# Four-layer transformer over 16 sequences, with causal and rotary layers

A Trainium2 kernel in raw Bass, and a series of changes to it. Each change is traced through the code, then its result is given.

The kernel takes 64 layer-and-sequence items, four layers of 16 sequences with 256 tokens each, through a software pipeline whose steps work on several sequences at once; `steps` emits the edges of a layer one by one and its middle as a `Fori` loop. TensorE does transposes, and projections, scores and the feed-forward products on operands split into high and low parts, in the eight PSUM banks of `B`. The vector engine takes row maxima, statistics and splits, the scalar engine exponentials and activations, Pool residuals, low parts and `rstd`, and the sync engine the DMAs. The negated maxima are transposed through bank 6, copied to `MT` and sent by DMA into rows 48 and 112 of `QS`, so that the second, transposed score product already has its maximum subtracted. In the pipeline, ordering between engines is by hand-written semaphores, and nearly all awaited values are computed from the sequence index.

## The inputs

The reference program's inputs, by name, type and shape:

~~~text
x: float32 [16, 256, 256]
cond_1024: float32 [16, 256]
L0_cond_wq: float32 [256, 256]
L0_cond_wk: float32 [64, 256]
L0_cond_wv: float32 [64, 256]
L0_cond_wo: float32 [256, 256]
L0_cond_w1: float32 [1024, 256]
L0_cond_b1: float32 [1024]
L0_cond_w2: float32 [256, 1024]
L0_cond_b2: float32 [256]
L0_cond_wc: float32 [1536, 256]
L0_cond_bc: float32 [1536]
L1_cond_Wqkv: float32 [256, 768]
L1_cond_Wproj: float32 [256, 256]
L1_cond_bproj: float32 [256]
L1_cond_W1: float32 [256, 1024]
L1_cond_b1: float32 [1024]
L1_cond_W2: float32 [1024, 256]
L1_cond_b2: float32 [256]
L1_cond_g1: float32 [256]
L1_cond_be1: float32 [256]
L1_cond_g2: float32 [256]
L1_cond_be2: float32 [256]
L1_cond_Wada: float32 [256, 1536]
L1_cond_bada: float32 [1536]
L2_cond_Wqkv: float32 [256, 768]
L2_cond_bqkv: float32 [768]
L2_cond_Wproj: float32 [256, 256]
L2_cond_bproj: float32 [256]
L2_cond_W1: float32 [256, 1024]
L2_cond_b1: float32 [1024]
L2_cond_W2: float32 [1024, 256]
L2_cond_b2: float32 [256]
L2_cond_Wt: float32 [256, 1536]
L2_cond_bt: float32 [1536]
L2_cond_g1: float32 [256]
L2_cond_be1: float32 [256]
L2_cond_g2: float32 [256]
L2_cond_be2: float32 [256]
L3_cond_g1: float32 [256]
L3_cond_g2: float32 [256]
L3_cond_w_qkv: float32 [256, 768]
L3_cond_b_qkv: float32 [768]
L3_cond_w_ao: float32 [256, 256]
L3_cond_b_ao: float32 [256]
L3_cond_w_fc: float32 [256, 2048]
L3_cond_b_fc: float32 [2048]
L3_cond_w_fo: float32 [1024, 256]
L3_cond_b_fo: float32 [256]
L3_cond_w_t1: float32 [256, 512]
L3_cond_b_t1: float32 [512]
L3_cond_w_t2: float32 [256, 1024]
L3_cond_b_t2: float32 [1024]
~~~

## The kernel

This version passes the check below. Parts that the changes do not touch are left out, as marked.

~~~python
import numpy as np
import concourse.bass as bass
from concourse import mybir
from contextlib import ExitStack
F32 = mybir.dt.float32
F32R = mybir.dt.float32r
BF16 = mybir.dt.bfloat16
ALU = mybir.AluOpType
ACT = mybir.ActivationFunctionType
AX = mybir.AxisListType
P = 128
NL = 4
NSEQ = 16
T = 256
D = 256
H = 16
HD = D // H
DFF = 1024
NT = T // P
KD = D // P
NJ = DFF // P
HB = H // 2
STK = 48
ROWS = 64
RING = 4
STACKED = 16 * 6
PRING = 8
NTILE = NL * NSEQ
SCALE = HD ** -0.5
MASKED = -1.0e30
EPS = (1e-5, 1e-5, 1e-5, float(np.finfo(np.float32).eps))
CAUSAL, ROPE = 1, 3
QKV_BIAS = (False, False, True, True)
WQ_COLS = (3 * D, 3 * D, 3 * D, 5 * D)
# ... lines 35 to 38 left out
NVEC = 46
C_S1, C_B1, C_S2, C_B2 = 0, 2, 4, 6
HP = H // 2
HQ = H // 4
S_BANKS = (4, 5) * HP
ST_BANKS = ((0, 7) + (4, 5, 1, 3) * 3 + (4, 5), (4, 5) * 3 + (1, 3) + (4, 5, 1, 3) * 2)
NORM2_AT = 4
CHUNK = 512
RAWS = 2
SPLIT_AT = (12, 13)
def build(nc, a, out):
    ctx = ExitStack()
    with ctx:
        def sb(name, shape, dt=F32):
            return ctx.enter_context(nc.sbuf_tensor(name, shape, dt))
        def sem(name):
            return ctx.enter_context(nc.semaphore(name))
        X = sb("X", [P, NSEQ, NT, D])
        IDENT = sb("IDENT", [P, P])
        IDENTB = sb("IDENTB", [P, P], BF16)
        MASK = sb("MASK", [P, 2, NT, P], BF16)
        ROT = sb("ROT", [P, 2, T])
        VEC = sb("VEC", [P, NL, NVEC])
        COND = sb("COND", [P, NL, 8, NSEQ])
        HALF = sb("HALF", [P, NT])
        WQ = [[sb(f"WQ{p}{x}", [P, KD, max(WQ_COLS[p::2])], F32R) for x in "hl"] for p in range(2)]
        WO = [sb(f"WO{x}", [P, KD, D], F32R) for x in "hl"]
        XQ = sb("XQ", [P, NT, D])
        TOK = sb("TOK", [P, NT, D])
        ST1, ST2 = sb("ST1", [P, NT, 6]), sb("ST2", [P, NT, 6])
        SPARE = sb("SPARE", [P, 1])
        MV1, MV2 = sb("MV1", [P, NT, 2]), sb("MV2", [P, NT, 2])
        RS1, RS2 = sb("RS1", [P, NT]), sb("RS2", [P, NT])
        TV1, TV2 = sb("TV1", [P, NT]), sb("TV2", [P, NT])
        RAW = [sb(f"RAW{i}", [P, CHUNK]) for i in range(RAWS)]
        HF = sb("HF", [P, KD, T])
        H1 = [sb(f"H1{x}", [P, KD, T], F32R) for x in "hl"]
        H2 = [sb(f"H2{x}", [P, KD, T], F32R) for x in "hl"]
        QHL = sb("QHL", [P, 2, KD, T], F32R)
        KHL = sb("KHL", [P, 2, KD, T], F32R)
        QS = sb("QS", [P, HB, T], F32R)
        KS = sb("KS", [P, HB, T], F32R)
        V = sb("V", [P, NT, H, 32])
        NEGM = sb("NEGM", [P, NT, H])
        MT = sb("MT", [HB, 2, T], F32R)
        PR = sb("PR", [P, PRING, NT, T])
        OR = sb("OR", [P, 4, T])
        RZ = sb("RZ", [P, NT, H])
        G = sb("G", [P, RING, T])
        GH = [sb(f"GH{x}", [P, RING, T], F32R) for x in "hl"]
        GA = sb("GA", [P, 2, D])
        GM = sb("GM", [P, 2, D])
        B = ctx.enter_context(nc.psum_tensor("B", [P, 8, 512], F32))
        def bank(n, parts=2):
            return B[:, n, :].rearrange("p (a b) -> p a b", a=parts)
# ... lines 94 to 113 left out
        g_scr = nc.dram_tensor("gate_scratch", [NL - 1, NSEQ, 4, D], F32, kind="Internal").ap()
        def columns(l, what):
            return {"q": WQ_COLS[l], "o": D, "1": W1_COLS[l], "2": D}[what]
# ... lines 117 to 124 left out
        def numbers(l, what):
            return [n for n, c in enumerate(order) if c[0] == l and c[1] == what]
        def by_vector(l, what):
            return what == "1" or what == "q" and l > 0
# ... lines 129 to 154 left out
        with ExitStack() as early:
            def esb(name, shape, dt=F32):
                return early.enter_context(nc.sbuf_tensor(name, shape, dt))
            CW = [esb(f"CW{l}", [P, KD, 6 * D]) for l in range(3)]
            CT1 = X[:, 8:10, :, :].rearrange("p s t d -> p s (t d)")
            CT2 = X[:, 10:14, :, :].rearrange("p (k s) t d -> p k (s t d)", k=KD)
            CT = esb("CT", [P, KD, NSEQ])
            SC = esb("SC", [P, KD, NSEQ])
            SLU = esb("SLU", [P, KD, NSEQ])
            Z3 = esb("Z3", [P, KD, NSEQ])
            U = esb("U", [P, 2, NSEQ])
            U2 = esb("U2", [P, 2, NSEQ])
            flat = PR[:].rearrange("p a b c -> p (a b c)")
            GR = flat[0:NSEQ, 0:12 * D].rearrange("p (l r d) -> p l r d", l=NL - 1, r=4)
            RB = [flat[0:NSEQ, 12 * D:16 * D].rearrange("p (r d) -> p r d", r=4), OR[0:NSEQ], G[0:NSEQ]]
# ... lines 170 to 174 left out
            def _(sp):
                x_in = a["x"].rearrange("s (t p) d -> p s t d", p=P)
                sp.dma_start(CT[:], a["c_t"]).then_inc(sp_cw[0], 16)
                sp.dma_start(VEC[:], a["vec"]).then_inc(sp_cw[0], 16)
                for l in range(3):
                    sp.dma_start(CW[l][:], a[f"cw{l}"].rearrange("(k p) n -> p k n", p=P)).then_inc(sp_cw[l], 16)
                    sp.dma_start(RB[l], a["rows"][l].partition_broadcast(NSEQ)).then_inc(sp_cw[l], 16)
                    if l == 0:
                        sp.dma_start(X[:, 0:8], x_in[:, 0:8]).then_inc(sp_x[0], 16)
                sp.dma_start(CT1, a["cw_t1"].rearrange("(k p) n -> p k n", p=P)).then_inc(sp_cw[ROPE], 16)
                sp.dma_start(CT2, a["cw_t2"].rearrange("(k p) n -> p k n", p=P)).then_inc(sp_cw[ROPE], 16)
                load_raw(sp, numbers(0, "q") + numbers(0, "o"))
                sp.dma_start(IDENT[:], a["ident"]).then_inc(sp_const, 16)
                sp.dma_start(ROT[:], a["rot"]).then_inc(sp_const, 16)
                sp.dma_start(MASK[:], a["mask"]).then_inc(sp_const, 16)
                sp.dma_start(IDENTB[:], a["ident_b"]).then_inc(sp_const, 16)
                sp.wait_ge(vr, 6)
                sp.dma_start(g_scr.rearrange("l s r d -> s l r d"), GR).then_inc(sp_gs, 16)
                sp.wait_ge(pm, NL)
                sp.dma_start(X[:, 8:16], x_in[:, 8:16]).then_inc(sp_x[1], 16)
                sp.wait_ge(sp_gs, 16)
                sp.wait_ge(sp_x[0], 16)
                sp.wait_ge(sp_const, 64)
            @block.gpsimd
            def _(po):
                nc.gpsimd.memset(HALF[:], -0.5).then_inc(po_init, 1)
                nc.gpsimd.memset(QS[:].bitcast(F32), 0.0).then_inc(po_init, 1)
                nc.gpsimd.memset(KS[:].bitcast(F32), 1.0).then_inc(po_init, 1)
                nc.gpsimd.memset(V[:], 0.0).then_inc(po_init, 1)
                split_lo(po, nc.gpsimd.tensor_tensor, po_w, 0, "q")
                split_lo(po, nc.gpsimd.tensor_tensor, po_w, 0, "o")
                po.wait_ge(po_init, 4)
                nc.gpsimd.memset(V[:, :, :, HD:HD + 1], 1.0).then_inc(po_init, 1)
                po.wait_ge(po_init, 5)
            @block.scalar
            def _(ac):
                ac.wait_ge(sp_cw[0], 16 * 4)
                nc.scalar.activation(SC[:], CT[:], ACT.Silu).then_inc(cc, 1)
                for n in numbers(0, "q"):
                    split_hi(ac, n)
                ac.wait_ge(pt, 1)
                for k in range(KD):
                    nc.scalar.activation(SLU[:, k, :], t1tile[:, KD + k, :], ACT.Silu,
                                         bias=VEC[:, ROPE, V_T1 + KD + k:V_T1 + KD + k + 1]).then_inc(ct, 1)
                for n in numbers(0, "o"):
                    split_hi(ac, n)
            @block.tensor
            def _(pe):
                pe.wait_ge(sp_cw[0], 16 * 4)
                pe.wait_ge(cc, 1)
                for l in range(NL):
                    if l > 0:
                        pe.wait_ge(sp_cw[l], 32)
                    if l == ROPE:
                        for f in range(2 * KD):
                            for k in range(KD):
                                last = nc.tensor.matmul(t1tile[:, f, :], CT1[:, k, f * P:(f + 1) * P], CT[:, k, :],
                                                        start=(k == 0), stop=(k == KD - 1))
                        last.then_inc(pt, 1)
                        pe.wait_ge(vz, KD)
                    else:
                        for r, c0 in enumerate((2 * D, 5 * D)):
                            for k in range(KD):
                                last = nc.tensor.matmul(bank(2 + l)[0:NSEQ, r, :], SC[:, k, :], CW[l][:, k, c0:c0 + D],
                                                        start=(k == 0), stop=(k == KD - 1))
                        last.then_inc(pg, 1)
                    w, m = (CT2, Z3) if l == ROPE else (CW[l], SC)
                    for c, c0 in enumerate(starts[l]):
                        for f in range(KD):
                            for k in range(KD):
                                last = nc.tensor.matmul(ctile[l][:, 2 * c + f, :],
                                                        w[:, k, c0 + f * P:c0 + (f + 1) * P], m[:, k, :],
                                                        start=(k == 0), stop=(k == KD - 1))
                    last.then_inc(pm, 1)
            @block.vector
            def _(dv):
# ... lines 251 to 254 left out
                def settle():
                    dv.wait_ge(dv_init, n[0])
                for l in range(NL):
                    if l == ROPE:
                        dv.wait_ge(ct, KD)
                        for k in range(KD):
                            nc.vector.scalar_tensor_tensor(Z3[:, k, :], t1tile[:, k, :], VEC[:, ROPE, V_T1 + k:V_T1 + k + 1],
                                                           SLU[:, k, :], ALU.add, ALU.mult).then_inc(vz, 1)
                    else:
                        dv.wait_ge(pg, 1 + l)
# ... lines 265 to 268 left out
                        for r in range(2):
                            nc.vector.tensor_tensor(GR[:, l, 2 * r + 1, :], GR[:, l, 2 * r, :], RB[l][:, 2 * r + 1, :],
                                                    ALU.mult).then_inc(vr, 1)
                    dv.wait_ge(pm, 1 + l)
                    for half, (sc, sh, g, be, cs, cb) in enumerate(((V_SC1, V_SH1, V_G1, V_BE1, C_S1, C_B1),
# ... lines 274 to 287 left out
        class Step:
            def __init__(self, t, layer):
                fixed = isinstance(t, int)
                self.first = fixed and t == -2
# ... lines 292 to 315 left out
        def seq(s):
            return slice(s, s + 1) if isinstance(s, int) else bass.ds(s, 1)
        def at_least(eng, s, value):
            if not isinstance(value, int) or value > 0:
                eng.wait_ge(s, value)
        def apart(eng):
            eng.nop(nofuse=True)
        def hidden_hi(eng, s, j):
            if s.lm == ROPE:
                eng.wait_ge(dv_gh, NJ * (s.m - NSEQ * ROPE) + j + 1)
            else:
                eng.wait_ge(ac_g, NJ * s.m + j + 1)
        def last_user(banks, h):
            return max((g for g in range(h) if banks[g] == banks[h]), default=None)
        def steps(eng, body):
            t = -2
            for l in range(NL):
                lo = NSEQ * l + 2 + (l in (0, ROPE))
                hi = NSEQ * l + NSEQ - 2
                while t < lo:
                    body(Step(t, None))
                    t += 1
                with eng.Fori(lo, hi) as i:
                    body(Step(i, l))
                t = hi
            while t < NTILE + 2:
                body(Step(t, None))
                t += 1
        block = ctx.enter_context(nc.Block())
        @block.tensor
        def _(pe):
# ... lines 347 to 354 left out
            def cols(w, c):
                return [v[:, :, c:c + P] for v in w]
# ... lines 357 to 360 left out
            def body(s):
                def mask(transposed, n):
                    dst = B[:, n, :].rearrange("p (b c) -> p b c", b=4)[:, 0:4:3, :]
                    return nc.tensor.matmul(dst, IDENTB[:], MASK[:, transposed], start=False, stop=True,
                                            skip_group_check=True)
                def score_pair(p):
                    a_, banks = s.a, S_BANKS
                    if p == 0:
                        at_least(pe, ac_exp, H * s.na)
                        for half in range(2):
                            pe.wait_ge(sp_stk[half], STACKED * (a_ + 1))
                    if p > 0:
                        pe.wait_ge(dv_max, H * a_ + 2 * p)
                    for i in range(NT):
                        for half in range(2):
                            h, b = 2 * p + half, ROWS * half
                            last = nc.tensor.matmul(bank(banks[h])[:, i, :], QS[b:b + STK, p, i * P:(i + 1) * P],
                                                    KS[b:b + STK, p, :], start=(i == 0 or s.la != CAUSAL),
                                                    stop=(s.la != CAUSAL), skip_group_check=(s.la == CAUSAL))
                            if s.la != CAUSAL and i == NT - 1:
                                last.then_inc(pe_s, 1)
                    if s.la == CAUSAL:
                        for h in (2 * p, 2 * p + 1):
                            mask(0, banks[h]).then_inc(pe_s, 1)
                def up(j):
                    m, dst = s.m, bank(3 - j % 2)
# ... lines 387 to 394 left out
                    elif s.lm == ROPE:
                        pe.wait_ge(dv_g, NJ * (m - NSEQ * ROPE) + j - 1)
                    else:
                        pe.wait_ge(ac_g, NJ * m + j - 1)
                    last = project(dst[:, 0, :], cols(W1, j * P), H2)
                    if s.lm == ROPE:
                        last = project(dst[:, 1, :], cols(W1, DFF + j * P), H2)
                    last.then_inc(pe_up, 1)
                def down(j, tiles=range(NT)):
# ... lines 404 to 408 left out
                    hidden_hi(pe, s, j)
                    pe.wait_ge(po_gl, NJ * m + j + 1)
                    for i in tiles:
                        for n, (x, y) in enumerate(((0, 0), (0, 1), (1, 0))):
# ... lines 413 to 415 left out
                    if i == NT - 1:
                        last.then_inc(pe_dn, 1)
                def to_features(dst, src):
                    for f in range(KD):
# ... lines 420 to 430 left out
                def outputs_to_features():
                    pe.wait_ge(dv_on, 2 * s.r + 2)
                    to_features(bank(6), TOK).then_inc(pe_ot2, 1)
                def output_projection():
                    weights(s.lr, "o")
# ... lines 436 to 442 left out
                def norm_1():
                    pe.wait_ge(dv_xn1, s.q + 1)
                    at_least(pe, dv_q, s.nq)
                    at_least(pe, dv_on, 2 * s.r_done)
                    to_features(bank(1), XQ).then_inc(pe_h1, 1)
                def norm_2():
                    at_least(pe, dv_q, s.q_done)
                    if s.a is not None and not rope:
                        pe.wait_ge(ac_exp, H * s.a + 1)
                    pe.wait_ge(dv_xn2, s.r + 1)
                    to_features(bank(0), TOK).then_inc(pe_h2, 1)
                wq, rope = WQ[s.lq % 2], s.lq == ROPE
                scored = s.a is not None
                def query(f):
                    if s.q is None:
                        return
                    if f == 0:
                        weights(s.lq, "q")
                        pe.wait_ge(dv_h1, s.q + 1)
                        pe.wait_ge(po_h1, s.q + 1)
                        if rope:
                            at_least(pe, dv_wo, s.r_done)
                    last = project(bank(1)[:, f, :], cols(wq, f * P), H1)
                    if rope:
                        last = project(bank(0)[:, f, :], cols(wq, 3 * D + f * P), H1)
                    if f == KD - 1:
                        last.then_inc(pe_q, 1)
                def key(f):
                    if s.q is None:
                        return
                    if f == 0:
                        if s.m is not None:
                            if s.lm == ROPE:
                                pe.wait_ge(dv_g, NJ * (s.m - NSEQ * ROPE) + NJ)
                            else:
                                pe.wait_ge(ac_g, NJ * s.m + NJ)
                        at_least(pe, ac_v, s.nq)
                        at_least(pe, dv_k, s.nq)
# ... lines 481 to 483 left out
                    if f == KD - 1:
                        last.then_inc(pe_k, 1)
                def values(i):
                    if s.q is None:
                        return
                    if rope and i == 0:
                        pe.wait_ge(dv_k, s.q + 1)
                    for k in range(KD):
                        last = product(bank(2)[:, i, :], [x[:, k, i * P:(i + 1) * P] for x in H1],
                                       [w[:, k, 2 * D:3 * D] for w in wq], k == 0, k == KD - 1)
                    if i == NT - 1:
                        last.then_inc(pe_v, 1)
                def maxima_to_rows(part):
                    pe.wait_ge(dv_max, H * s.a + HB * (part + 1))
                    if part == 0:
                        at_least(pe, ac_ot, s.r_done)
                        at_least(pe, dv_ot, s.r_done)
                    else:
                        pe.wait_ge(ac_mt, 2 * s.a + 1)
                    for i in range(NT):
                        last = nc.tensor.transpose(B[0:HB, 6, part * T + i * P:part * T + (i + 1) * P],
                                                   NEGM[:, i, HB * part:HB * part + HB], IDENT[:])
                    last.then_inc(pe_mt, 1)
                def transposed_pair(p):
                    a_, banks = s.a, ST_BANKS[rope]
                    if p % HQ == 0:
                        pe.wait_ge(sp_mt[p // HQ], 32 * (a_ + 1))
                    before = last_user(banks, 2 * p + 1)
                    if before is not None:
                        pe.wait_ge(ac_exp, H * a_ + before + 1)
                    for h in (2 * p, 2 * p + 1) if before is None else ():
                        if banks[h] == 0:
                            at_least(pe, dv_wo, s.r_done)
                        elif banks[h] == 7:
                            at_least(pe, dv_dn, s.m_done)
                        elif banks[h] == 1:
                            at_least(pe, dv_q, s.q_done)
                        elif banks[h] == 3:
                            at_least(pe, dv_k, s.q_done)
                    for k in range(NT):
                        for half in range(2):
                            h, b = 2 * p + half, ROWS * half
                            last = nc.tensor.matmul(bank(banks[h])[:, k, :], KS[b:b + ROWS, p, k * P:(k + 1) * P],
                                                    QS[b:b + ROWS, p, :], start=(k == 0 or s.la != CAUSAL),
                                                    stop=(s.la != CAUSAL), skip_group_check=(s.la == CAUSAL))
                            if s.la != CAUSAL and k == NT - 1:
                                last.then_inc(pe_st, 1)
                    if s.la == CAUSAL:
                        for h in (2 * p, 2 * p + 1):
                            mask(1, banks[h]).then_inc(pe_st, 1)
                def outputs(g):
                    a_ = s.a
                    pe.wait_ge(ac_exp, H * a_ + 4 * g + 4)
                    if g == 0:
                        pe.wait_ge(ac_v, a_ + 1)
                        pe.wait_ge(ac_mt, 2 * (a_ + 1))
                    if g == 2:
                        at_least(pe, dv_dn, s.m_done)
                    for k in range(NT):
                        c = slice(k * P if s.la == CAUSAL else 0, T)
                        for j in range(4):
                            h = 4 * g + j
                            last = nc.tensor.matmul(bank(6 + g // 2)[32 * j:32 * j + 32, g % 2, c],
                                                    V[:, k, h, :], PR[:, h % PRING, k, c],
                                                    start=(k == 0), stop=(k == NT - 1))
# ... lines 549 to 553 left out
                def down_if(*js):
                    for j in js:
                        if s.m is not None:
                            down(j)
                def scores_if(p):
                    if scored:
                        score_pair(p)
# ... lines 561 to 578 left out
                down_if(4)
                scores_if(2)
                up_if(7)
                if s.q is not None:
                    norm_1()
                scores_if(3)
                down_if(5, 6)
                scores_if(4)
                down_if(7)
                if scored:
                    maxima_to_rows(0)
                query(0)
                scores_if(5)
                query(1)
                scores_if(6)
                key(0)
                scores_if(7)
                key(1)
                if s.a is not None:
                    if not rope:
# ... lines 599 to 619 left out
        def _(ac):
            def table(function):
                nc.scalar.activation(SPARE[:], HALF[:, 0:1], function).then_inc(ac_table, 1)
            def cond(s, layer, sequence, c):
                return COND[:, layer, c, seq(sequence)]
            def body(s):
# ... lines 626 to 630 left out
                for j in range(NJ) if s.m is not None else ():
                    m = s.m
                    ac.wait_ge(pe_up, NJ * m + j + 1)
                    if j == 0:
                        at_least(ac, dv_k, s.nq)
                    at_least(ac, po_gl, NJ * m + j + 1 - RING)
                    if s.lm == ROPE:
                        nc.scalar.activation(G[:, j % RING, :], bank(3 - j % 2)[:, 1, :], ACT.Silu,
                                             bias=VEC[:, ROPE, V_B1 + NJ + j:V_B1 + NJ + j + 1]).then_inc(ac_g, 1)
                    else:
                        at_least(ac, pe_dn, NJ * m + j + 1 - RING)
# ... lines 642 to 651 left out
                if s.a is not None:
                    a_ = s.a
                    def rows_of_maxima(part):
                        ac.wait_ge(pe_mt, 2 * a_ + part + 1)
                        at_least(ac, sp_mt[part], 32 * s.na)
                        nc.scalar.activation(MT[:, part, :], B[0:HB, 6, part * T:part * T + T],
                                             ACT.Copy).then_inc(ac_mt, 1)
                    table(ACT.Exp)
                    rows_of_maxima(0)
                    for h in range(H):
                        ac.wait_ge(pe_st, H * a_ + h + 1)
                        at_least(ac, pe_pv, 4 * a_ + h // 4 - 1)
                        src = bank(ST_BANKS[s.lq == ROPE][h])
# ... lines 665 to 668 left out
                        else:
                            last = nc.scalar.activation(PR[:, h % PRING, :, :], src, ACT.Exp, scale=SCALE)
                        last.then_inc(ac_exp, 1)
                        if h == 1:
                            rows_of_maxima(1)
# ... lines 674 to 698 left out
            def evacuate(s, half):
                ac.wait_ge(pe_pv, 4 * s.a + 2 * half + 2)
                at_least(ac, pe_ot1, 2 * s.r_done)
                nc.scalar.activation(OR[:, 2 * half:2 * half + 2, :], bank(6 + half), ACT.Copy).then_inc(ac_o, 1)
            def modulate(s, tile, layer, sequence, second, only=None):
                if tile is None:
                    return
# ... lines 706 to 721 left out
        def _(dv):
            def statistics(x, st, mv, s_st, s_mv, n):
                for i in range(NT):
                    last = nc.vector.bn_stats(st[:, i, :], x[i])
                last.then_inc(s_st, 1)
                dv.wait_ge(s_st, n + 1)
                apart(dv)
                for i in range(NT):
                    last = nc.vector.bn_aggr(mv[:, i, :], st[:, i, :])
                last.then_inc(s_mv, 1)
            def normalise(dst, x, mv, rs, s_xn, rms):
                for i in range(NT):
                    if rms:
                        last = nc.vector.tensor_scalar(dst[:, i, :], x[i], rs[:, i:i + 1], None, ALU.mult)
                    else:
                        last = nc.vector.tensor_scalar(dst[:, i, :], x[i], mv[:, i, 0:1], rs[:, i:i + 1],
                                                       ALU.subtract, ALU.mult)
                last.then_inc(s_xn, 1)
            def tokens(sequence):
                return [X[:, seq(sequence), i, :] for i in range(NT)]
            def body(s):
                def maximum(h):
                    a_, src, c = s.a, bank(S_BANKS[h]), HB * (h // HB) + HQ * (h % 2) + h // 2 % HQ
                    dv.wait_ge(pe_s, H * a_ + h + 1)
                    if h == 0:
                        at_least(dv, pe_mt, 2 * s.na)
# ... lines 748 to 751 left out
                    else:
                        last = nc.vector.tensor_reduce(NEGM[:, :, c], src, op=ALU.max, axis=AX.X, negate=True)
                    last.then_inc(dv_max, 1)
                def hidden(j):
                    m = s.m
                    if s.lm == ROPE:
                        dv.wait_ge(ac_g, NJ * m + j + 1)
                        nc.vector.scalar_tensor_tensor(G[:, j % RING, :], bank(3 - j % 2)[:, 0, :],
                                                       VEC[:, ROPE, V_B1 + j:V_B1 + j + 1], G[:, j % RING, :],
                                                       ALU.add, ALU.mult).then_inc(dv_g, 1)
                        dv.wait_ge(dv_g, NJ * (m - NSEQ * ROPE) + j + 1)
                        at_least(dv, pe_dn, NJ * m + j + 1 - RING)
                        nc.vector.tensor_copy(GH[0][:, j % RING, :], G[:, j % RING, :]).then_inc(dv_gh, 1)
                def maxima(p):
                    if s.a is not None:
                        maximum(2 * p)
                        maximum(2 * p + 1)
                def split_1():
                    if s.q is None:
                        return
                    dv.wait_ge(ac_h1, s.q + 1)
                    at_least(dv, pe_v, s.nq)
                    at_least(dv, pe_wo, s.r_done)
                    nc.vector.tensor_copy(H1[0][:], HF[:]).then_inc(dv_h1, 1)
                def normalised_outputs():
                    at_least(dv, pe_h2, s.nr)
                    for i in range(NT):
# ... lines 779 to 782 left out
                        nc.vector.tensor_tensor(TOK[:, i, :].rearrange("p (h d) -> p h d", h=H), heads[:, :, 0:HD],
                                                RZ[:, i, :].unsqueeze(2).to_broadcast([P, H, HD]),
                                                ALU.mult).then_inc(dv_on, 1)
                def outputs_lo():
                    dv.wait_ge(ac_ot, s.r + 1)
# ... lines 788 to 795 left out
                for j in range(NJ):
                    if s.m is not None:
                        hidden(j)
                    if s.r is not None:
                        if j == 1:
                            normalised_outputs()
                        if j == 3:
                            outputs_lo()
                        if j == 4:
                            dv.wait_ge(pe_wo, s.r + 1)
                            multiply(s, bank(0), GA, sp_ga, s.r, s.lr).then_inc(dv_wo, 1)
                    if j >= 4:
                        maxima(j - 4)
                split_1()
                maxima(4)
                maxima(5)
                if s.m is not None:
                    dv.wait_ge(pe_dn, NJ * s.m + NJ)
                    at_least(dv, po_x1, s.r_done)
                    multiply(s, bank(7), GM, sp_gm, s.m, s.lm).then_inc(dv_dn, 1)
                maxima(6)
                def statistics_2():
                    if s.r is not None:
                        dv.wait_ge(po_x1, s.r + 1)
                        statistics(tokens(s.sr), ST2, MV2, dv_st2, dv_mv2, s.r)
                def statistics_1():
                    if s.n is not None:
                        if isinstance(s.n, int) and s.n == 4:
                            dv.wait_ge(sp_x[1], 16)
                        if s.ln > 0:
                            dv.wait_ge(po_x2, s.n - (NSEQ - 1))
                        statistics(tokens(s.sn), ST1, MV1, dv_st1, dv_mv1, s.n)
                def normalise_2():
                    if s.r is not None:
                        dv.wait_ge(po_rs2, s.r + 1)
                        at_least(dv, po_x2, s.m_done)
                        normalise(TOK, tokens(s.sr), MV2, RS2, dv_xn2, s.lr == ROPE)
                def split_q():
                    if s.q is not None:
                        split_qk(s, pe_q, QHL, 1, 0, V_BQ, V_BQR, dv_qh, dv_q, 0)
                def split_k():
                    if s.q is not None:
                        split_qk(s, pe_k, KHL, 3, 2, V_BK, V_BKR, dv_kh, dv_k, 1)
                if s.lq == ROPE:
                    maxima(7)
                    statistics_2()
                    split_q()
                    statistics_1()
                    normalise_2()
                    split_k()
                else:
                    split_q()
                    maxima(7)
                    split_k()
                    statistics_2()
                    statistics_1()
                    normalise_2()
                if s.n is not None:
                    dv.wait_ge(po_rs1, s.n + 1)
                    at_least(dv, pe_h1, s.q_done)
                    normalise(XQ, tokens(s.sn), MV1, RS1, dv_xn1, s.ln == ROPE)
                if s.r is not None:
                    dv.wait_ge(ac_h2, s.r + 1)
                    at_least(dv, pe_up, NJ * s.m_done)
                    nc.vector.tensor_copy(H2[0][:], HF[:]).then_inc(dv_h2, 1)
                if s.conv_q is not None:
                    split_lo(dv, nc.vector.tensor_tensor, dv_w, s.conv_q, "q")
                if s.conv_12 is not None:
                    split_lo(dv, nc.vector.tensor_tensor, dv_w, s.conv_12, "1")
            def multiply(s, src, rows, s_rows, n, layer):
                if layer == ROPE:
                    return nc.vector.tensor_copy(TOK[:], src)
                dv.wait_ge(s_rows, 16 * (n + 1))
                return nc.vector.tensor_tensor(TOK[:], src, rows[:, 0:1, :].to_broadcast([P, NT, D]), ALU.mult)
            def split_qk(s, s_pe, dst, nbank, nswap, vb, vbr, s_hi, s_lo, which):
                dv.wait_ge(s_pe, s.q + 1)
                for half in range(2):
                    at_least(dv, sp_stk[half], STACKED * s.nq)
                if s.lq == ROPE:
                    if s.m is not None:
                        dv.wait_ge(po_gl, NJ * s.m_done)
                    if which == 1:
                        dv.wait_ge(dv_q, s.q + 1)
                    r = s.q - NSEQ * ROPE
                    for c, nb, b in ((0, nbank, vb), (1, nswap, vbr)):
                        for f in range(KD):
                            last = nc.vector.scalar_tensor_tensor(G[:, 2 * c + f, :], bank(nb)[:, f, :],
                                                                  VEC[:, ROPE, b + f:b + f + 1], ROT[:, c, :],
                                                                  ALU.add, ALU.mult)
                    last.then_inc(dv_rot, 1)
                    dv.wait_ge(dv_rot, 2 * r + which + 1)
                    nc.vector.tensor_tensor(G[:, 0:2, :], G[:, 0:2, :], G[:, 2:4, :], ALU.add).then_inc(dv_rot2, 1)
                    dv.wait_ge(dv_rot2, 2 * r + which + 1)
                    nc.vector.tensor_copy(dst[:, 0], G[:, 0:2, :]).then_inc(s_hi, 1)
                    dv.wait_ge(s_hi, s.q + 1)
                    nc.vector.tensor_tensor(dst[:, 1], G[:, 0:2, :], dst[:, 0].bitcast(F32), ALU.subtract).then_inc(s_lo, 1)
                elif QKV_BIAS[s.lq]:
                    for f in range(KD):
                        last = nc.vector.tensor_scalar(dst[:, 0, f, :], bank(nbank)[:, f, :],
                                                       VEC[:, s.lq, vb + f:vb + f + 1], None, ALU.add)
                    last.then_inc(s_hi, 1)
                    dv.wait_ge(s_hi, s.q + 1)
                    for f in range(KD):
                        last = nc.vector.scalar_tensor_tensor(dst[:, 1, f, :], bank(nbank)[:, f, :],
                                                              VEC[:, s.lq, vb + f:vb + f + 1],
                                                              dst[:, 0, f, :].bitcast(F32), ALU.add, ALU.subtract)
                    last.then_inc(s_lo, 1)
                else:
                    nc.vector.tensor_copy(dst[:, 0], bank(nbank)).then_inc(s_hi, 1)
                    dv.wait_ge(s_hi, s.q + 1)
                    nc.vector.tensor_tensor(dst[:, 1], bank(nbank), dst[:, 0].bitcast(F32), ALU.subtract).then_inc(s_lo, 1)
            steps(dv, body)
        @block.gpsimd
        def _(po):
            def rstd(mv, rs, tv, s_mv, s_t, s_rs, n, layer):
                po.wait_ge(s_mv, n + 1)
                if layer == ROPE:
                    nc.gpsimd.tensor_tensor(tv[:], mv[:, :, 0], mv[:, :, 0], ALU.mult).then_inc(s_t, 1)
                    po.wait_ge(s_t, n + 2 * (n - NSEQ * ROPE) + 1)
                    nc.gpsimd.tensor_tensor(tv[:], tv[:], mv[:, :, 1], ALU.add).then_inc(s_t, 1)
                    po.wait_ge(s_t, n + 2 * (n - NSEQ * ROPE) + 2)
                    apart(po)
                    nc.gpsimd.tensor_scalar(tv[:], tv[:], EPS[layer], None, ALU.add).then_inc(s_t, 1)
                    po.wait_ge(s_t, n + 2 * (n - NSEQ * ROPE) + 3)
                else:
                    apart(po)
                    nc.gpsimd.tensor_scalar(tv[:], mv[:, :, 1], EPS[layer], None, ALU.add).then_inc(s_t, 1)
                    po.wait_ge(s_t, n + 1)
                nc.gpsimd.tensor_tensor(rs[:], tv[:], HALF[:], ALU.pow).then_inc(s_rs, 1)
            def bias_rows(layer, n):
                return not (layer == 0 and n == 0)
            def x_of(sequence):
                return X[:, seq(sequence), :, :].rearrange("p a t d -> p (a t) d")
            def residual_1(s):
                x = x_of(s.sr)
                po.wait_ge(dv_xn1, s.r + 1)
                po.wait_ge(sp_ga, 16 * (s.r + 1))
                apart(po)
                nc.gpsimd.tensor_tensor(x, x, GA[:, 1:2, :].to_broadcast([P, NT, D]), ALU.add).then_inc(po_xb1, 1)
                po.wait_ge(po_xb1, s.r + 1)
                po.wait_ge(dv_wo, s.r + 1)
                apart(po)
                nc.gpsimd.tensor_tensor(x, x, TOK[:], ALU.add).then_inc(po_x1, 1)
            def body(s):
                for j in range(NJ):
# ... lines 941 to 947 left out
                if s.m is not None:
                    m, xm = s.m, x_of(s.sm)
                    po.wait_ge(dv_xn2, m + 1)
                    po.wait_ge(sp_gm, 16 * (m + 1))
                    apart(po)
                    nc.gpsimd.tensor_tensor(xm, xm, GM[:, 1:2, :].to_broadcast([P, NT, D]), ALU.add).then_inc(po_xb2, 1)
                    po.wait_ge(po_xb2, m + 1)
                    po.wait_ge(dv_dn, m + 1)
                    apart(po)
                    nc.gpsimd.tensor_tensor(xm, xm, TOK[:], ALU.add).then_inc(po_x2, 1)
                if s.r is not None:
                    rstd(MV2, RS2, TV2, dv_mv2, po_t2, po_rs2, s.r, s.lr)
                if s.n is not None:
                    rstd(MV1, RS1, TV1, dv_mv1, po_t1, po_rs1, s.n, s.ln)
                if s.r is not None:
                    po.wait_ge(ac_h2, s.r + 1)
                    po.wait_ge(dv_h2, s.r + 1)
                    nc.gpsimd.tensor_tensor(H2[1][:], HF[:], H2[0][:].bitcast(F32), ALU.subtract).then_inc(po_h2, 1)
                if s.conv_o is not None:
                    split_lo(po, nc.gpsimd.tensor_tensor, po_w, s.conv_o, "o")
                if s.conv_12 is not None:
                    split_lo(po, nc.gpsimd.tensor_tensor, po_w, s.conv_12, "2")
            def low_1(s):
                if s.q is None:
                    return
                po.wait_ge(dv_h1, s.q + 1)
                nc.gpsimd.tensor_tensor(H1[1][:], HF[:], H1[0][:].bitcast(F32), ALU.subtract).then_inc(po_h1, 1)
            steps(po, body)
        @block.sync
        def _(sp):
            def hold(s, value):
                at_least(sp, s, value)
                apart(sp)
            def rows(dst, layer, sequence, half):
                if layer == ROPE:
                    return dst[:], a["rows_last"][half].partition_broadcast(P)
# ... lines 984 to 989 left out
            def body(s):
                if s.r is not None:
                    hold(dv_wo, s.nr)
                    hold(po_xb1, s.nr)
                    sp.dma_start(*rows(GA, s.lr, s.sr, 0)).then_inc(sp_ga, 16)
                if s.m is not None:
                    hold(dv_dn, s.nm)
                    hold(po_xb2, s.nm)
                    sp.dma_start(*rows(GM, s.lm, s.sm, 1)).then_inc(sp_gm, 16)
                    if s.lm == ROPE and not (isinstance(s.m, int) and s.m == NSEQ * ROPE):
                        store(s, s.m - 1, s.sm - 1)
                if s.a is not None:
                    for part in range(2):
                        hold(ac_mt, 2 * s.a + part + 1)
                        for half in range(2):
                            row = ROWS * half + STK
                            sp.dma_start(QS[row:row + 1, HQ * part:HQ * part + HQ, :].bitcast(F32),
                                         MT[HQ * half:HQ * half + HQ, part, :].bitcast(F32)).then_inc(sp_mt[part], 16)
                loads = s.new_weights(numbers)
                if s.conv_12:
# ... lines 1010 to 1012 left out
                if s.q is not None:
                    for half in range(2):
                        hold(sp_stk[half], STACKED * s.nq)
                    for s_dv, src, dst, ranks in ((dv_q, QHL, QS, (0, 1, 0)), (dv_k, KHL, KS, (0, 0, 1))):
# ... lines 1017 to 1019 left out
                        for half in range(2):
                            for r, x in enumerate(ranks):
                                row = ROWS * half + HD * r
                                sp.dma_start(dst[row:row + HD, :, :].bitcast(F32),
                                             src[:, x, half, :].bitcast(F32)).then_inc(sp_stk[half], 16)
                load_raw(sp, loads[RAWS:])
            steps(sp, body)
# ... lines 1027 to 1031 left out
    def cols(v):
        return np.asarray(v).reshape(-1, P).T
# ... lines 1034 to 1037 left out
    def spread(w):
        return np.repeat(w.T.reshape(D, 4, 1, HD), rep, axis=2).reshape(D, D)
# ... lines 1040 to 1043 left out
    def stacked(q, k, v, *rotated):
        return np.concatenate([q[:, paired], k[:, paired], v, *(w[:, swap][:, paired] for w in rotated)], axis=1)
# ... lines 1046 to 1095 left out
def kernel(**inputs):
# ... lines 1097 to 1100 left out
    aps = {k[3:]: nc.dram_tensor(k, v.shape, mybir.dt.from_np(v.dtype), kind="ExternalInput").ap() for k, v in arrays.items()}
    out = nc.dram_tensor("out", (NSEQ, T, D), F32, kind="ExternalOutput").ap()
# ... lines 1103 to 1105 left out
~~~

## The check

Each version is built for the chip and then run in the instruction-level simulator with its race detector on. The run must end, and the outputs must be finite and agree with the reference within bounds. A version can fail by a data race (a PSUM bank conflict among them), a semaphore race, a deadlock, NaN or inf, wrong values, a read of memory that it has not written, or a refusal by the build. The simulator fills memory that was never written with NaN and refuses most reads of bytes that still belong to an earlier tile.

## Change 1, to the kernel above

~~~diff
--- before.py
+++ after.py
@@ -508,11 +508,11 @@
                     a_, banks = s.a, ST_BANKS[rope]
                     if p % HQ == 0:
                         pe.wait_ge(sp_mt[p // HQ], 32 * (a_ + 1))
-                    before = last_user(banks, 2 * p + 1)
-                    if before is not None:
-                        pe.wait_ge(ac_exp, H * a_ + before + 1)
-                    for h in (2 * p, 2 * p + 1) if before is None else ():
-                        if banks[h] == 0:
+                    for h in (2 * p, 2 * p + 1):
+                        before = last_user(banks, h)
+                        if before is not None:
+                            pe.wait_ge(ac_exp, H * a_ + before + 1)
+                        elif banks[h] == 0:
                             at_least(pe, dv_wo, s.r_done)
                         elif banks[h] == 7:
                             at_least(pe, dv_dn, s.m_done)
~~~

The change has `transposed_pair` look up `last_user` for each head of the pair and wait on `ac_exp`, or else on the first-use semaphore, head by head. Two things are to be checked: whether the waits before each pair's matmuls cover the last `ac_exp` reader of both banks, and whether each bank without an earlier head in `ST_BANKS` is free of its previous contents when first written.

In both layouts of `ST_BANKS` the two heads of a pair take banks (0, 7), (4, 5) or (1, 3), always even head first. So where head 2p+1 has an earlier user g, head 2p has g-1. Without rotation, pair 3 holds heads 6 and 7, whose earlier users are 2 and 3, and the waits are `ac_exp` at 16a+3 and 16a+4. Each exponential raises `ac_exp` once, and the Trainium skill's PSUM page gives the ScalarE queue as strict FIFO, so 16a+4 counts the reads of bank 4 by head 2 and of bank 5 by head 3. The even head's wait is one lower and is met by the same increments, so it can block nothing more.

Pair 0 without rotation has no earlier user: bank 0 waits for `dv_wo` and bank 7 for `dv_dn`, each raised by the `multiply` that reads that bank. Banks 1 and 3 wait for `dv_q` and `dv_k`, raised by `split_qk` after reading them. Banks 4 and 5 match no branch in the old or the new form, so the instructions ahead of their first pair are identical in the two. Every bank is free when written.

Verdict: it passes the check.

Result: the version passed the check.

## Change 2, to the kernel above

~~~diff
--- before.py
+++ after.py
@@ -498,8 +498,6 @@
                     if part == 0:
                         at_least(pe, ac_ot, s.r_done)
                         at_least(pe, dv_ot, s.r_done)
-                    else:
-                        pe.wait_ge(ac_mt, 2 * s.a + 1)
                     for i in range(NT):
                         last = nc.tensor.transpose(B[0:HB, 6, part * T + i * P:part * T + (i + 1) * P],
                                                    NEGM[:, i, HB * part:HB * part + HB], IDENT[:])
~~~

The change removes the wait on `ac_mt` that `maxima_to_rows` made before the transposes of its second part. Two things are to be checked: whether the scalar engine's copy of part 0 from bank 6 into `MT` is ordered before part 1's transposes write that bank, and whether the `ac_ot` and `dv_ot` waits made for part 0 cover bank 6 for part 1 as well.

`rows_of_maxima(0)` reads columns 0 to 255 of bank 6 on partitions 0 to 7 and raises `ac_mt`. Part 1's transposes write columns 256 to 511 of the same bank and partitions. Between the parts, where `s.lm` is not yet `ROPE`, `key(0)` waits for `ac_g` at `NJ * s.m + NJ`, the eighth hidden activation; the scalar engine issues `table(ACT.Exp)` and the copy only after that one. Part 1 itself waits for `dv_max` at 16a+16, whose reductions read banks 4 and 5 and do not follow the copy. The `sp_mt[0]` wait of `transposed_pair(0)` does follow it, but with `s.lq == ROPE` that pair writes banks 4 and 5, which part 1's `dv_max` wait frees from heads 14 and 15, so part 1 stands ahead of it.

The `ac_ot` and `dv_ot` waits of part 0 release the earlier contents of bank 6, and part 1 follows on the same queue, so that place holds.

The copy's read and part 1's writes are therefore unordered on bank 6. The Trainium skill's PSUM page counts this as a collision even at disjoint columns: a data race.

Verdict: it fails with a data race.

Result: the version failed with a data race.

~~~text
PsumBankConflict: PSUM bank conflict (core 0): PE WRITE(B) and the earlier Activation READ(B) both use PSUM bank 6, partitions 0-31, and nothing orders them: the earlier instruction is Activation instruction #2410 and engine PE is only synchronized with Activation instructions through #2408. Two engines may not access one 2048-byte PSUM bank within the same 32-partition quadrant at the same time, reads included and whether or not their bytes overlap (here partitions 0-7 on Activation and 0-7 on PE): the bank is one single-ported RAM per partition and the hardware does not arbitrate. On trn2 the NEFF runs to completion and NRT reports TRAINIUM_NC_ERROR_TYPE_PSUM_COLLISION (NRT_EXEC_COMPLETED_WITH_ERR, code 1004), a colliding read can return corrupted data and a colliding Activation or DVE write is mostly dropped; measured for every pairing of a PE write, an Activation read or write and a DVE read or write in one block, clean across quadrants and across banks. Order the two with a semaphore wait, or put them on different banks. (neuron-cc's scheduler fences such pairs, in a pass concourse does not run; Tile serializes the accesses to each PSUM bank.)
[cut]
~~~

## Change 3, on top of change 1

~~~diff
--- before.py
+++ after.py
@@ -69,7 +69,7 @@
         SPARE = sb("SPARE", [P, 1])
         MV1, MV2 = sb("MV1", [P, NT, 2]), sb("MV2", [P, NT, 2])
         RS1, RS2 = sb("RS1", [P, NT]), sb("RS2", [P, NT])
-        TV1, TV2 = sb("TV1", [P, NT]), sb("TV2", [P, NT])
+        TV = sb("TV", [P, NT])
         RAW = [sb(f"RAW{i}", [P, CHUNK]) for i in range(RAWS)]
         HF = sb("HF", [P, KD, T])
         H1 = [sb(f"H1{x}", [P, KD, T], F32R) for x in "hl"]
@@ -369,8 +369,10 @@
                         at_least(pe, ac_exp, H * s.na)
                         for half in range(2):
                             pe.wait_ge(sp_stk[half], STACKED * (a_ + 1))
-                    if p > 0:
-                        pe.wait_ge(dv_max, H * a_ + 2 * p)
+                    for h in (2 * p, 2 * p + 1):
+                        before = last_user(banks, h)
+                        if before is not None:
+                            pe.wait_ge(dv_max, H * a_ + before + 1)
                     for i in range(NT):
                         for half in range(2):
                             h, b = 2 * p + half, ROWS * half
@@ -498,8 +500,6 @@
                     if part == 0:
                         at_least(pe, ac_ot, s.r_done)
                         at_least(pe, dv_ot, s.r_done)
-                    else:
-                        pe.wait_ge(ac_mt, 2 * s.a + 1)
                     for i in range(NT):
                         last = nc.tensor.transpose(B[0:HB, 6, part * T + i * P:part * T + (i + 1) * P],
                                                    NEGM[:, i, HB * part:HB * part + HB], IDENT[:])
@@ -907,21 +907,21 @@
             steps(dv, body)
         @block.gpsimd
         def _(po):
-            def rstd(mv, rs, tv, s_mv, s_t, s_rs, n, layer):
+            def rstd(mv, rs, s_mv, s_t, s_rs, n, layer):
                 po.wait_ge(s_mv, n + 1)
                 if layer == ROPE:
-                    nc.gpsimd.tensor_tensor(tv[:], mv[:, :, 0], mv[:, :, 0], ALU.mult).then_inc(s_t, 1)
+                    nc.gpsimd.tensor_tensor(TV[:], mv[:, :, 0], mv[:, :, 0], ALU.mult).then_inc(s_t, 1)
                     po.wait_ge(s_t, n + 2 * (n - NSEQ * ROPE) + 1)
-                    nc.gpsimd.tensor_tensor(tv[:], tv[:], mv[:, :, 1], ALU.add).then_inc(s_t, 1)
+                    nc.gpsimd.tensor_tensor(TV[:], TV[:], mv[:, :, 1], ALU.add).then_inc(s_t, 1)
                     po.wait_ge(s_t, n + 2 * (n - NSEQ * ROPE) + 2)
                     apart(po)
-                    nc.gpsimd.tensor_scalar(tv[:], tv[:], EPS[layer], None, ALU.add).then_inc(s_t, 1)
+                    nc.gpsimd.tensor_scalar(TV[:], TV[:], EPS[layer], None, ALU.add).then_inc(s_t, 1)
                     po.wait_ge(s_t, n + 2 * (n - NSEQ * ROPE) + 3)
                 else:
                     apart(po)
-                    nc.gpsimd.tensor_scalar(tv[:], mv[:, :, 1], EPS[layer], None, ALU.add).then_inc(s_t, 1)
+                    nc.gpsimd.tensor_scalar(TV[:], mv[:, :, 1], EPS[layer], None, ALU.add).then_inc(s_t, 1)
                     po.wait_ge(s_t, n + 1)
-                nc.gpsimd.tensor_tensor(rs[:], tv[:], HALF[:], ALU.pow).then_inc(s_rs, 1)
+                nc.gpsimd.tensor_tensor(rs[:], TV[:], HALF[:], ALU.pow).then_inc(s_rs, 1)
             def bias_rows(layer, n):
                 return not (layer == 0 and n == 0)
             def x_of(sequence):
@@ -956,9 +956,9 @@
                     apart(po)
                     nc.gpsimd.tensor_tensor(xm, xm, TOK[:], ALU.add).then_inc(po_x2, 1)
                 if s.r is not None:
-                    rstd(MV2, RS2, TV2, dv_mv2, po_t2, po_rs2, s.r, s.lr)
+                    rstd(MV2, RS2, dv_mv2, po_t2, po_rs2, s.r, s.lr)
                 if s.n is not None:
-                    rstd(MV1, RS1, TV1, dv_mv1, po_t1, po_rs1, s.n, s.ln)
+                    rstd(MV1, RS1, dv_mv1, po_t1, po_rs1, s.n, s.ln)
                 if s.r is not None:
                     po.wait_ge(ac_h2, s.r + 1)
                     po.wait_ge(dv_h2, s.r + 1)
~~~

The change replaces `TV1` and `TV2` by one `TV`, derives `score_pair`'s `dv_max` waits from `last_user`, and removes the `ac_mt` wait in `maxima_to_rows`. Two things are to be checked: whether the `pow` that reads `TV` is ordered before the next `rstd` writes it, and whether the copy of part 0 from bank 6 into `MT` precedes part 1's transposes.

Pool calls `rstd` on `MV2` and then on `MV1`. The first call ends with the `pow` that reads `TV` into `RS2` and raises `po_rs2`. The second opens with a wait for `dv_mv1`, a nop from `apart(po)`, and the `tensor_scalar` that writes `TV`. On the vector engine `statistics_1`, which raises `dv_mv1`, precedes `normalise_2`, which awaits `po_rs2`; so `dv_mv1` can be up before the `pow` is done. Pool's own wait on `po_t2` covers only the instruction before the `pow`. The write of `TV` is unordered after that read: a data race, open from sequence 0 on. By the Trainium skill's GPSIMD page each core finishes its own 16 partitions of one instruction before the next, so a chip would not be harmed here; the check's detector still requires the order.

Part 1's transposes also lose their wait for the `MT` copy of part 0 from bank 6. With `s.lq == ROPE`, pair 0 needs banks 4 and 5, freed by part 1's `dv_max` wait, so `sp_mt[0]` comes too late to order them. Those steps begin at layer 3, long after `TV` is first shared.

Verdict: it fails with a data race.

Result: the version failed with a data race.

~~~text
RaceCondition: Single-core race (core 0)
WRITE(TV) without proper synchronization with prior op READ(TV) which is Pool instruction #33, but this WRITE is only synchronized with Pool instructions through #32.
Prior Instruction I-15556 :  PL TensorTensor wait:S[po_t2]>=1 out=[dt.float32@RS2_set:[[2, 128], [1, 2]]] in=[dt.float32@TV_set:[[2, 128], [1, 2]], dt.float32@HALF_set:[[2, 128], [1, 2]]] op=AluOpType.pow  update:S[po_rs2]++1
Current Instruction I-15559 :  PL TensorScalarPtr out=[dt.float32@TV_set:[[2, 128], [1, 2]]] in=[dt.float32@MV1_set+1:[[4, 128], [2, 2]], 0.00001] op0=AluOpType.add reverse0=False op1=AluOpType.bypass reverse1=False apply_transpose=False is_tensor_scalar_addr=False is_scalar_tensor_tensor=False is_tensor_tensor_scan=False negate_second_output=False  update:S[po_t1]++1
~~~

## Change 4, on top of change 1

~~~diff
--- before.py
+++ after.py
@@ -506,16 +506,13 @@
                     last.then_inc(pe_mt, 1)
                 def transposed_pair(p):
                     a_, banks = s.a, ST_BANKS[rope]
-                    if p % HQ == 0:
-                        pe.wait_ge(sp_mt[p // HQ], 32 * (a_ + 1))
+                    if p == 0:
+                        for half in range(2):
+                            pe.wait_ge(sp_mt[half], 16 * (a_ + 1))
                     for h in (2 * p, 2 * p + 1):
                         before = last_user(banks, h)
                         if before is not None:
                             pe.wait_ge(ac_exp, H * a_ + before + 1)
-                        elif banks[h] == 0:
-                            at_least(pe, dv_wo, s.r_done)
-                        elif banks[h] == 7:
-                            at_least(pe, dv_dn, s.m_done)
                         elif banks[h] == 1:
                             at_least(pe, dv_q, s.q_done)
                         elif banks[h] == 3:
@@ -536,7 +533,7 @@
                     pe.wait_ge(ac_exp, H * a_ + 4 * g + 4)
                     if g == 0:
                         pe.wait_ge(ac_v, a_ + 1)
-                        pe.wait_ge(ac_mt, 2 * (a_ + 1))
+                        pe.wait_ge(ac_mt, a_ + 1)
                     if g == 2:
                         at_least(pe, dv_dn, s.m_done)
                     for k in range(NT):
@@ -585,8 +582,6 @@
                 down_if(5, 6)
                 scores_if(4)
                 down_if(7)
-                if scored:
-                    maxima_to_rows(0)
                 query(0)
                 scores_if(5)
                 query(1)
~~~

The change removes the `maxima_to_rows(0)` call and the `dv_wo` and `dv_dn` waits in `transposed_pair`, and lowers the awaited `sp_mt` and `ac_mt` values. Two things are to be checked: whether the `sp_mt` values awaited mean that all maxima rows have landed in `QS`, and whether `pe_mt` reaches every value that `rows_of_maxima` awaits.

For each part the sync engine issues two copies from `MT` into `QS`, and each adds 16 to `sp_mt[part]`, 32 per sequence. `transposed_pair` now awaits 16(a+1): 16 for sequence 0, half the total, and 32 for sequence 1, which sequence 0 alone supplies. The value no longer means that the rows have landed. This fault, and the lost `dv_wo` and `dv_dn` waits for banks 0 and 7, lie at or behind that wait in `transposed_pair(0)`, and PE does not get past it.

`pe_mt` was raised once by each part. For sequence 0 the scalar engine stops in `rows_of_maxima(0)` at `ac.wait_ge(pe_mt, 2 * a_ + part + 1)`, which asks for 1. Part 0's call is deleted, and part 1 transposes only after `pe.wait_ge(ac_mt, 2 * s.a + 1)`, again 1. `ac_mt` is raised by the very copy that waits for `pe_mt`. The sync engine's `hold(ac_mt, 2 * s.a + part + 1)` also waits for 1, so `sp_mt[0]` stays at 0 and PE cannot pass `transposed_pair(0)` either. The scalar engine waits for PE, and PE, directly or through the sync engine, for the scalar engine: a deadlock.

Verdict: it deadlocks.

Result: the version deadlocked.

~~~text
DeadlockException: Deadlock detected!
simulate(): machine quiescent with 28 timeline(s) still parked — deadlock:
  core 0 I-12367: parked on SemWait { wait: SyncWait { sync_type: semaphore, id: 139, ant_name: Some("ac_w"), wait_mode: sem_ge_imm, wait_value: Some(6), wait_reg: None }, receive_overhead_ns: 7 }
  core 0 I-12369: parked on DeviceAcquire { device: Engine { engine: DVE, component: WAIT_STAGE }, role: OTHER, parts: DeviceParts { mask: 65535, mode: 0 } }
  core 0 I-12371: parked on DeviceAcquire { device: Engine { engine: DVE, component: WAIT_STAGE }, role: OTHER, parts: DeviceParts { mask: 65535, mode: 0 } }
  core 0 I-12373: parked on DeviceAcquire { device: Engine { engine: DVE, component: WAIT_STAGE }, role: OTHER, parts: DeviceParts { mask: 65535, mode: 0 } }
[cut]
~~~

## Change 5, to the kernel above

~~~diff
--- before.py
+++ after.py
@@ -369,8 +369,10 @@
                         at_least(pe, ac_exp, H * s.na)
                         for half in range(2):
                             pe.wait_ge(sp_stk[half], STACKED * (a_ + 1))
-                    if p > 0:
-                        pe.wait_ge(dv_max, H * a_ + 2 * p)
+                    for h in (2 * p, 2 * p + 1):
+                        before = last_user(banks, h)
+                        if before is not None:
+                            pe.wait_ge(dv_max, H * a_ + before + 1)
                     for i in range(NT):
                         for half in range(2):
                             h, b = 2 * p + half, ROWS * half
~~~

The change replaces `score_pair`'s single `dv_max` wait per pair with one wait per head, computed from `last_user(banks, h)`. Two things are to be checked: whether pair 0, for which `last_user` gives no head, is kept off banks 4 and 5 until their previous readers finish, and whether the waits for later pairs reach the `dv_max` count that frees both banks.

At p = 0 `last_user` returns nothing for heads 0 and 1, and `at_least(pe, ac_exp, H * s.na)` still stands in front of the matmuls. It counts all 16 exponentials of every earlier sequence, among them the last on banks 4 and 5: heads 14 and 15 in `ST_BANKS[0]`, 12 and 13 in `ST_BANKS[1]`. The earlier sequence's reductions are covered too. The scalar engine runs `rows_of_maxima(1)` between heads 1 and 2, after `pe_mt` reaches 2a+2 for that sequence; PE raises that count behind its own `dv_max` wait at 16a+16, the last reduction.

For p from 1 to 7 both banks have an earlier user two heads back, since `S_BANKS` alternates 4 and 5. Head 2p waits for `dv_max` at 16a+2p-1, head 2p+1 at 16a+2p. For pair 7 that is 16a+13 and 16a+14, the counts of `maximum(12)` on bank 4 and `maximum(13)` on bank 5. The higher value equals the removed `H * a_ + 2 * p`, and the lower is met on the way to it. Neither bank is rewritten while being read, and no new dependence arises.

Verdict: it passes the check.

Result: the version passed the check.
